# Adding a run-time choice between the windowed edge pipeline and a general per-tile gather/scatter path in the GNN kernel

A Trainium2 kernel in raw Bass, reviewed for correctness before it was run.

## The reference

~~~python
import numpy as np
import jax
import jax.numpy as jnp
def _softmax(x, axis=-1):
    return jax.nn.softmax(x, axis=axis)
def _gelu(x):
    return jax.nn.gelu(x, approximate=True)
def _silu(x):
    return jax.nn.silu(x)
def _sigmoid(x):
    return jax.nn.sigmoid(x)
def _layernorm(x, axis=-1, eps=1e-05):
    m = jnp.mean(x, axis=axis, keepdims=True)
    v = jnp.var(x, axis=axis, keepdims=True)
    return (x - m) / jnp.sqrt(v + eps)
def _scatter_add(tgt, idx, src, axis=0):
    return tgt.at[idx].add(src)
def _segment_sum(src, seg, n):
    return jax.ops.segment_sum(src, seg, n)
kernel_name = 'mk_gnn_preln_d1_gnn_r8_ce48a6'
def setup_inputs(seed: int=0):
    np.random.seed(seed)
    _w = jnp.asarray
    def _rec_inputs():
        import jax
        import jax.numpy as jnp
        _gk = jax.random.key(seed)
        x = -0.000202 + 1 * jax.random.normal(jax.random.fold_in(_gk, 1), (12500, 128), jnp.float32)
        src = jax.random.randint(jax.random.fold_in(_gk, 2), (400000,), 0, 12500, jnp.int32)
        dst = jax.random.randint(jax.random.fold_in(_gk, 3), (400000,), 0, 12500, jnp.int32)
        _o = jnp.argsort(dst, stable=True)
        src = src[_o]
        dst = dst[_o]
        edge_attr_32 = 0.000196303 + 1.00016 * jax.random.normal(jax.random.fold_in(_gk, 11), (400000, 32), jnp.float32)
        return (x, src, dst, edge_attr_32)
    x, src, dst, edge_attr_32 = _rec_inputs()
    def _L0_gnn_setup():
        import jax, jax.numpy as jnp
        import numpy as np
        N, E = (6250, 100000)
        ND, ED, OD = (128, 32, 128)
        key = jax.random.key(seed)
        ks = jax.random.split(key, 12)
        inp = {'x': jax.random.normal(ks[0], (N, ND), dtype=jnp.float32), 'ei': jax.random.randint(ks[1], (2, E), 0, N, dtype=jnp.int64), 'ea': jax.random.normal(ks[2], (E, ED), dtype=jnp.float32), 'w1': jax.random.normal(ks[3], (2 * ND + ED, OD), dtype=jnp.float32) / np.sqrt(2 * ND + ED), 'b1': jnp.zeros((OD,), dtype=jnp.float32), 'w2': jax.random.normal(ks[4], (OD, OD), dtype=jnp.float32) / np.sqrt(OD), 'b2': jnp.zeros((OD,), dtype=jnp.float32), 'w_ih': jax.random.normal(ks[5], (OD, 3 * ND), dtype=jnp.float32) / np.sqrt(OD), 'b_ih': jnp.zeros((3 * ND,), dtype=jnp.float32), 'w_hh': jax.random.normal(ks[6], (ND, 3 * ND), dtype=jnp.float32) / np.sqrt(ND), 'b_hh': jnp.zeros((3 * ND,), dtype=jnp.float32)}
        return inp
    _L0_gnn_all = _L0_gnn_setup()
    _L0_gnn_in = {k: v for k, v in _L0_gnn_all.items() if k in ('w1', 'b1', 'w2', 'b2', 'w_ih', 'b_ih', 'w_hh', 'b_hh')}
    del _L0_gnn_all
    return {'x': x, 'src': src, 'dst': dst, 'edge_attr_32': edge_attr_32, 'L0_gnn_w1': _L0_gnn_in['w1'], 'L0_gnn_b1': _L0_gnn_in['b1'], 'L0_gnn_w2': _L0_gnn_in['w2'], 'L0_gnn_b2': _L0_gnn_in['b2'], 'L0_gnn_w_ih': _L0_gnn_in['w_ih'], 'L0_gnn_b_ih': _L0_gnn_in['b_ih'], 'L0_gnn_w_hh': _L0_gnn_in['w_hh'], 'L0_gnn_b_hh': _L0_gnn_in['b_hh']}
def reference(x, src, dst, edge_attr_32, L0_gnn_w1, L0_gnn_b1, L0_gnn_w2, L0_gnn_b2, L0_gnn_w_ih, L0_gnn_b_ih, L0_gnn_w_hh, L0_gnn_b_hh):
    import jax
    import jax.numpy as jnp
    def _L0_gnn_ref(x, ei, ea, w1, b1, w2, b2, w_ih, b_ih, w_hh, b_hh):
        import jax, jax.numpy as jnp
        import numpy as np
        N, E = (6250, 100000)
        ND, ED, OD = (128, 32, 128)
        s, d = (ei[0], ei[1])
        h = jnp.concatenate([x[s], x[d], ea], axis=-1)
        m = jax.nn.relu(h @ w1 + b1) @ w2 + b2
        agg = jax.ops.segment_sum(m, d, num_segments=x.shape[0])
        gi = agg @ w_ih + b_ih
        gh = x @ w_hh + b_hh
        i_r, i_z, i_n = jnp.split(gi, 3, axis=-1)
        h_r, h_z, h_n = jnp.split(gh, 3, axis=-1)
        r = jax.nn.sigmoid(i_r + h_r)
        z = jax.nn.sigmoid(i_z + h_z)
        n = jnp.tanh(i_n + r * h_n)
        return (1.0 - z) * n + z * x
    edge_index = jnp.stack([src, dst])
    h = jnp.maximum(_layernorm(x, axis=-1), 0.0)
    x = x + _L0_gnn_ref(h, edge_index, edge_attr_32, L0_gnn_w1, L0_gnn_b1, L0_gnn_w2, L0_gnn_b2, L0_gnn_w_ih, L0_gnn_b_ih, L0_gnn_w_hh, L0_gnn_b_hh)
    return x
_drawn_inputs = setup_inputs
def setup_inputs(seed=0):
    import zlib
    import numpy as np
    out = dict(_drawn_inputs(seed))
    spreads = {'L0_gnn_b1': (0.0, 0.1),
     'L0_gnn_b2': (0.0, 0.1),
     'L0_gnn_b_ih': (0.0, 0.766),
     'L0_gnn_b_hh': (0.0, 0.8)}
    factors = {}
    for name, (base, spread) in spreads.items():
        noise = np.random.default_rng([zlib.crc32(name.encode()), seed]).standard_normal(out[name].shape)
        drawn = base * np.exp(spread * noise) if base else spread * noise
        out[name] = jnp.asarray(drawn.astype(out[name].dtype))
    for name, factor in factors.items():
        out[name] = (out[name] * factor).astype(out[name].dtype)
    return out
~~~

## The kernel before

This version passed the check below.

~~~python
from contextlib import ExitStack
import concourse.bass as bass
from concourse import mybir
ALU = mybir.AluOpType
ACT = mybir.ActivationFunctionType
AX = mybir.AxisListType
F32 = mybir.dt.float32
I32 = mybir.dt.int32
P = 128
EPS = 1e-05
N = 12500
NT = -(-N // P)
NPAD = NT * P
NB = 7
HALF = 4
BATCHES = NT // NB
TAIL = N - (NT - 1) * P
assert BATCHES % 2 == 0 and BATCHES * NB == NT
E = 400000
T = 5
G = 5
GE = T * P
GROUPS = E // GE
CHUNKS = GROUPS // G
assert CHUNKS * G * GE == E
ED = 32
W = P - ED
BMAX = N - W
FN = N // CHUNKS
assert FN * CHUNKS == N
LAG = 2
D = 128
GATES = 3 * D
ROW = D + 4
def gnn_kernel(nc, x, src_cols, dst_cols, dst_rows, dst_tiles, ea_t, w1, b1, w2, b2, w_ih, b_ih, w_hh, b_hh, out):
    p_rows = nc.dram_tensor("p_rows", [NPAD, D], F32, kind="Internal").ap()
    q_rows = nc.dram_tensor("q_rows", [NPAD, D], F32, kind="Internal").ap()
    base_f_dram = nc.dram_tensor("base_f_dram", [CHUNKS, G], F32, kind="Internal").ap()
    base_i_dram = nc.dram_tensor("base_i_dram", [CHUNKS, G], I32, kind="Internal").ap()
    with ExitStack() as ctx:
        def sb(name, shape, dt=F32):
            return ctx.enter_context(nc.sbuf_tensor(name, shape, dt))
        def sem(name):
            return ctx.enter_context(nc.semaphore(name))
        def sems(name, n):
            return [sem(f"{name}{i}") for i in range(n)]
        acc = sb("acc", [P, NPAD])
        xt = acc[:, :].rearrange("p (n f) -> p n f", f=D)
        hT = sb("hT", [P, NPAD])
        low = sb("low", [P, NPAD])
        deg = low[0:1, :]
        SW = NB * 2 * D
        stage = [low[:, k * SW:(k + 1) * SW].rearrange("p (n f) -> p n f", f=2 * D) for k in range(2)]
        at = 2 * SW
        dst_nat = low[0:CHUNKS, at:at + G * GE].bitcast(I32)
        at += G * GE
        base_bc = low[:, at:at + GROUPS]
        at += GROUPS
        w1ab = low[:, at:at + 2 * D]
        at += 2 * D
        w2_sb = low[:, at:at + D]
        at += D
        w2T = low[:, at:at + D]
        at += D
        wih_sb = low[:, at:at + GATES]
        at += GATES
        b1_bc = low[:, at:at + D]
        at += D
        xn = [low[:, at + k * NB * D:at + (k + 1) * NB * D] for k in range(2)]
        at += 2 * NB * D
        hT_batch = [low[:, at + k * NB * D:at + (k + 1) * NB * D] for k in range(2)]
        at += 2 * NB * D
        assert at <= NPAD
        dst_int = sb("dst_int", [P, GROUPS * T], I32)
        dst_rel = dst_int[:, :].bitcast(F32)
        rows = sb("rows", [P, G, T, D])
        onehot = sb("onehot", [P, G, T, W])
        lhs = sb("lhs", [P, G, GE])
        rhs = sb("rhs", [P, G, D])
        idx = sb("idx", [P, G, T], I32)
        base_i = sb("base_i", [1, GROUPS], I32)
        ident = sb("ident", [P, P])
        iota_w = sb("iota_w", [P, W])
        ones = sb("ones", [P, 1])
        w2ih = sb("w2ih", [P, GATES])
        whh_sb = sb("whh_sb", [P, GATES])
        b2_col = sb("b2_col", [P, 1])
        b2ih = sb("b2ih", [1, GATES])
        bih_col = sb("bih_col", [P, 3])
        bhh_col = sb("bhh_col", [P, 3])
        brz_col = sb("brz_col", [P, 2])
        eps_col = sb("eps_col", [P, 1])
        zero1 = sb("zero1", [1, 1])
        stats = sb("stats", [P, 2, NB, 6])
        mv = sb("mv", [P, 2, NB, 2])
        std = sb("std", [P, 2, NB])
        rstd = sb("rstd", [P, 2, NB])
        gmin = sb("gmin", [P, G])
        gmax = sb("gmax", [P, G])
        base_f = sb("base_f", [P, G])
        base_n = sb("base_n", [P, G], I32)
        viol = sb("viol", [P, 4])
        floor_c = sb("floor_c", [P, 1])
        flag_f = sb("flag_f", [1, 1])
        flag_i = sb("flag_i", [1, 1], I32)
        rz = sb("rz", [P, 2, FN])
        cand = sb("cand", [P, FN])
        upd = sb("upd", [P, FN])
        x_fin = sb("x_fin", [FN, D])
        out_fin = sb("out_fin", [FN, D])
        ps = ctx.enter_context(nc.psum_tensor("ps", [P, 4096], F32))
        onehotT_ps = ps[0:W, 0:GE]
        pre_ps = [ps[:, 1024 + k * 1024:1024 + k * 1024 + GE] for k in range(2)]
        seg_ps = ps[:, 3072:3072 + 2 * W]
        gate_ps = ps[:, 3584:3584 + 4 * FN].rearrange("p (g n) -> p g n", g=4)
        back_ps = ps[0:FN, 3584:3584 + D]
        xT_ps = [ps[:, k * 1024:k * 1024 + NB * D] for k in range(2)]
        pq_ps = [ps[:, 2048:2048 + HALF * 2 * D].rearrange("p (n f) -> p n f", f=2 * D),
                 ps[:, 3072:3072 + (NB - HALF) * 2 * D].rearrange("p (n f) -> p n f", f=2 * D)]
        setup_ps = ps[:, 0:512]
        w1_in, weights_in, bias_in, dst_in, dstn_in, b1_in = (sem(n) for n in ("w1_in", "weights_in", "bias_in", "dst_in", "dstn_in", "b1_in"))
        ident_zeroed, consts_ready, ranges_ready, viol_ready, violT_ready, flag_ready = (sem(n) for n in (
            "ident_zeroed", "consts_ready", "ranges_ready", "viol_ready", "violT_ready", "flag_ready"))
        base_stored, base_bc_in, base_i_in, eps_set, dve_chain = (sem(n) for n in ("base_stored", "base_bc_in", "base_i_in", "eps_set", "dve_chain"))
        w2T_ready, w2T_copied, w2ih_ready, w2ih_copied = (sem(n) for n in ("w2T_ready", "w2T_copied", "w2ih_ready", "w2ih_copied"))
        pad_zeroed, x_tail_in = sem("pad_zeroed"), sem("x_tail_in")
        x_in = sems("x_in", 2)
        stats_done, aggr_done, std_ready, rstd_done = (sems(n, 2) for n in ("stats_done", "aggr_done", "std_ready", "rstd_done"))
        xn_ready, xT_ready, hT_ready, hT_kept = (sems(n, 2) for n in ("xn_ready", "xT_ready", "hT_ready", "hT_kept"))
        pq_ready = sems("pq_ready", 2)
        pq_copied = sems("pq_copied", 2)
        q_biased, pq_stored = (sems(n, 2) for n in ("q_biased", "pq_stored"))
        dst_rel_ready, acc_zeroed, deg_zeroed = sem("dst_rel_ready"), sem("acc_zeroed"), sem("deg_zeroed")
        idx_in, ea_in, q_in, rows_in = (sems(n, G) for n in ("idx_in", "ea_in", "q_in", "rows_in"))
        onehot_ready, onehotT_ready, lhs_ready, pre_ready = (sems(n, G) for n in ("onehot_ready", "onehotT_ready", "lhs_ready", "pre_ready"))
        summed, message_ready, seg_ready, acc_added = (sems(n, G) for n in ("summed", "message_ready", "seg_ready", "acc_added"))
        gates_ready, rz_ready, n_pre_ready, cand_ready, upd_ready, back_ready, out_ready, x_fin_in, stored = (sem(n) for n in (
            "gates_ready", "rz_ready", "n_pre_ready", "cand_ready", "upd_ready", "back_ready", "out_ready", "x_fin_in", "stored"))
        fin_chain = sem("fin_chain")
        block = ctx.enter_context(nc.Block())
        def wait(eng, s, value):
            if not (isinstance(value, int) and value <= 0):
                eng.wait_ge(s, value)
        def before(c, s, back):
            c2, s2 = (c, s - back) if s >= back else (c - 1, s - back + G)
            return None if isinstance(c, int) and c2 < 0 else (c2, s2)
        def over_chunks(eng, body):
            for c in range(LAG):
                body(c)
            with eng.Fori(LAG, CHUNKS) as c:
                body(c)
        @block.sync
        def _(sp):
            sp.dma_start(w1ab[:, 0:D], w1[0:D, :]).then_inc(w1_in, 16)
            sp.dma_start(w1ab[:, D:2 * D], w1[D:2 * D, :]).then_inc(w1_in, 16)
            def load_x(k, par):
                xv = x[0:(NT - 1) * P, :].rearrange("(n p) f -> p n f", p=P)
                sp.dma_start(xt[:, bass.ds(k * NB, NB), :], xv[:, bass.ds(k * NB, NB), :]).then_inc(x_in[par], 16)
            load_x(0, 0)
            load_x(1, 1)
            sp.wait_ge(pad_zeroed, 1)
            sp.dma_start(xt[0:TAIL, NT - 1, :], x[(NT - 1) * P:N, :]).then_inc(x_tail_in, 16)
            with sp.Fori(1, BATCHES // 2 - 1) as i:
                for par in range(2):
                    sp.wait_ge(x_in[par], i * 16)
                    load_x(i * 2 + par, par)
            k = BATCHES - 2
            sp.wait_ge(x_in[0], k // 2 * 16)
            load_x(k, 0)
            sp.wait_ge(x_in[1], k // 2 * 16)
            k = BATCHES - 1
            xv = x[0:(NT - 1) * P, :].rearrange("(n p) f -> p n f", p=P)
            sp.dma_start(xt[:, k * NB:NT - 1, :], xv[:, k * NB:NT - 1, :]).then_inc(x_in[1], 16)
            for s in range(G):
                sp.dma_start(rhs[W:P, s, :], w1[2 * D:2 * D + ED, :]).then_inc(weights_in, 16)
            sp.dma_start(w2_sb, w2).then_inc(weights_in, 16)
            sp.dma_start(wih_sb, w_ih).then_inc(weights_in, 16)
            sp.dma_start(whh_sb[:], w_hh).then_inc(weights_in, 16)
            for par in range(2):
                sp.wait_ge(pq_stored[par], BATCHES // 2 * 32)
            sp.wait_ge(base_i_in, 16)
            def load_group(c, s):
                wait(sp, rows_in[s], c * (16 * T))
                sp.dma_start(idx[:, s, :], src_cols[bass.ds(c * (G * P) + s * P, P), :]).then_inc(idx_in[s], 16)
                wait(sp, pre_ready[s], c)
                sp.dma_start(lhs[W:P, s, :], ea_t[:, bass.ds(c * (G * GE) + s * GE, GE)]).then_inc(ea_in[s], 16)
                b = sp.value_load(base_i[0:1, bass.ds(c * G + s, 1)], min_val=0, max_val=BMAX)
                sp.dma_start(rhs[0:W, s, :], q_rows[bass.ds(b, W), :]).then_inc(q_in[s], 16)
            def chunk(c):
                for s in range(G):
                    load_group(c, s)
            over_chunks(sp, chunk)
        @block.gpsimd
        def _(pool):
            nc.gpsimd.memset(ident[:], 0.0).then_inc(ident_zeroed, 1)
            nc.gpsimd.memset(xt[:, NT - 1, :], 0.0).then_inc(pad_zeroed, 1)
            nc.gpsimd.memset(ones[:], 1.0)
            nc.gpsimd.memset(zero1[:], 0.0)
            nc.gpsimd.iota(iota_w[:], [[1, W]], base=0, channel_multiplier=0, allow_small_or_imprecise_dtypes=True)
            nc.gpsimd.iota(floor_c[:], [[1, 1]], base=-FN, channel_multiplier=FN, allow_small_or_imprecise_dtypes=True)
            pool.wait_ge(ident_zeroed, 1)
            nc.gpsimd.affine_select(out=ident[:], in_=ident[:], compare_op=ALU.not_equal, fill=1.0, base=0,
                                    pattern=[[-1, P]], channel_multiplier=1).then_inc(consts_ready, 1)
            pool.wait_ge(b1_in, 16)
            pv = p_rows.rearrange("(n p) f -> p n f", p=P)
            qv = q_rows.rearrange("(n p) f -> p n f", p=P)
            with pool.Fori(0, BATCHES // 2) as i:
                for par in range(2):
                    for half in range(2):
                        pool.wait_ge(pq_copied[half], i * 2 + par + 1)
                    qs = stage[par][:, :, D:2 * D]
                    nc.gpsimd.tensor_tensor(qs, qs, b1_bc.unsqueeze(1).to_broadcast([P, NB, D]), ALU.add).then_inc(q_biased[par], 1)
                    pool.wait_ge(b1_in, 16)
                    pool.wait_ge(q_biased[par], i + 1)
                    pool.dma_start(pv[:, bass.ds((i * 2 + par) * NB, NB), :], stage[par][:, :, 0:D]).then_inc(pq_stored[par], 16)
                    pool.dma_start(qv[:, bass.ds((i * 2 + par) * NB, NB), :], qs).then_inc(pq_stored[par], 16)
            for par in range(2):
                pool.wait_ge(pq_stored[par], BATCHES // 2 * 32)
            arrived_reg = pool.alloc_register("indices_arrived")
            def chunk(c):
                arrived = c * 16 + 16
                if not isinstance(c, int):
                    pool.reg_add(arrived_reg, c * 16, 16)
                    arrived = arrived_reg
                for s in range(G):
                    pool.wait_ge(pq_stored[1], BATCHES // 2 * 32)
                    pool.wait_ge(idx_in[s], arrived)
                    wait(pool, seg_ready[s], c)
                    for t in range(T):
                        pool.indirect_dma_start(
                            out=rows[:, s, t, :], out_offset=None, in_=p_rows[:, :],
                            in_offset=bass.IndirectOffsetOnAxis(ap=idx[:, s, t:t + 1], axis=0)).then_inc(rows_in[s], 16)
            over_chunks(pool, chunk)
        @block.scalar
        def _(act):
            act.dma_start(dst_nat, dst_rows).then_inc(dstn_in, 16)
            act.dma_start(dst_int[:], dst_cols).then_inc(dst_in, 16)
            act.dma_start(b1_bc, b1.unsqueeze(0).to_broadcast([P, D])).then_inc(b1_in, 16)
            act.dma_start(b2_col[:], b2.unsqueeze(1)).then_inc(bias_in, 16)
            act.dma_start(bih_col[:], b_ih).then_inc(bias_in, 16)
            act.dma_start(bhh_col[:], b_hh).then_inc(bias_in, 16)
            act.wait_ge(ranges_ready, 1)
            act.dma_start(base_f_dram, base_f[0:CHUNKS, :]).then_inc(base_stored, 16)
            act.dma_start(base_i_dram, base_n[0:CHUNKS, :]).then_inc(base_stored, 16)
            act.wait_ge(base_stored, 32)
            act.dma_start(base_i[:], base_i_dram.rearrange("(o c) g -> o (c g)", o=1)).then_inc(base_i_in, 16)
            act.dma_start(base_bc, base_f_dram.rearrange("(o c) g -> o (c g)", o=1).to_broadcast([P, GROUPS])).then_inc(base_bc_in, 16)
            act.wait_ge(eps_set, 1)
            def batches(i, first):
                for par in range(2):
                    act.wait_ge(aggr_done[par], i + 1)
                    nc.scalar.activation(std[:, par, :], mv[:, par, :, 1], ACT.Sqrt, bias=eps_col[:]).then_inc(std_ready[par], 1)
                for par in range(2):
                    act.wait_ge(xT_ready[par], i + 1)
                    if not first:
                        act.wait_ge(pq_ready[1], i * 2 + par - 1)
                    nc.scalar.activation(hT_batch[par], xT_ps[par], ACT.Relu).then_inc(hT_ready[par], 1)
                    nc.scalar.activation(hT[:, bass.ds((i * 2 + par) * (NB * D), NB * D)], xT_ps[par], ACT.Relu).then_inc(hT_kept[par], 1)
                    if not first:
                        act.wait_ge(pq_stored[par], i * 32)
                    act.wait_ge(pq_ready[0], i * 2 + par + 1)
                    nc.scalar.copy(stage[par][:, 0:HALF, :], pq_ps[0]).then_inc(pq_copied[0], 1)
                    act.wait_ge(pq_ready[1], i * 2 + par + 1)
                    nc.scalar.copy(stage[par][:, HALF:NB, :], pq_ps[1]).then_inc(pq_copied[1], 1)
            batches(0, True)
            with act.Fori(1, BATCHES // 2) as i:
                batches(i, False)
            act.wait_ge(w2T_ready, 1)
            nc.scalar.copy(w2T, setup_ps[:, 0:D]).then_inc(w2T_copied, 1)
            act.wait_ge(w2ih_ready, 1)
            nc.scalar.copy(w2ih[:], setup_ps[:, 0:GATES]).then_inc(w2ih_copied, 1)
            act.wait_ge(w2ih_ready, 2)
            nc.scalar.copy(b2ih[:], setup_ps[0:1, 0:GATES]).then_inc(w2ih_copied, 1)
            for par in range(2):
                act.wait_ge(pq_stored[par], BATCHES // 2 * 32)
            act.wait_ge(dst_rel_ready, 1)
            nc.scalar.copy(deg[0:1, 0:N], zero1[0:1, 0:1].to_broadcast([1, N])).then_inc(deg_zeroed, 1)
            def copy_onehot(c, s):
                act.wait_ge(onehotT_ready[s], c + 1)
                wait(act, pre_ready[s], c)
                nc.scalar.copy(lhs[0:W, s, :], onehotT_ps).then_inc(lhs_ready[s], 1)
            def relu_message(c, s):
                act.wait_ge(summed[s], c + 1)
                m = rows[:, s, :, :]
                nc.scalar.activation(m, m, ACT.Relu).then_inc(message_ready[s], 1)
            def load_x_fin(n):
                wait(act, out_ready, n)
                act.dma_start(x_fin[:], x[bass.ds(n * FN, FN), :]).then_inc(x_fin_in, 16)
            def gate_activations(n):
                act.wait_ge(gates_ready, n + 1)
                wait(act, upd_ready, n)
                for g in range(2):
                    last = nc.scalar.activation(rz[:, g, :], gate_ps[:, g, :], ACT.Sigmoid, bias=brz_col[:, g:g + 1])
                last.then_inc(rz_ready, 1)
            def candidate(n):
                act.wait_ge(n_pre_ready, n + 1)
                nc.scalar.activation(cand[:], cand[:], ACT.Tanh, bias=bih_col[:, 2:3]).then_inc(cand_ready, 1)
            def store(n):
                act.wait_ge(out_ready, n + 1)
                act.dma_start(out[bass.ds(n * FN, FN), :], out_fin[:]).then_inc(stored, 16)
            def chunk(c):
                live = not isinstance(c, int) or c >= LAG
                n = c - LAG
                if live:
                    load_x_fin(n)
                for s in range(G):
                    copy_onehot(c, s)
                    old = before(c, s, 2)
                    if old:
                        relu_message(*old)
                    if live and s == 3:
                        gate_activations(n)
                        candidate(n)
                    if live and s == 4:
                        store(n)
            over_chunks(act, chunk)
            for back in (2, 1):
                relu_message(CHUNKS - 1, G - back)
            for n in range(CHUNKS - LAG, CHUNKS):
                load_x_fin(n)
                gate_activations(n)
                candidate(n)
                store(n)
            act.wait_ge(stored, CHUNKS * 16)
        @block.vector
        def _(dve):
            chain = [0]
            def link(ins):
                chain[0] += 1
                ins.then_inc(dve_chain, 1)
                dve.wait_ge(dve_chain, chain[0])
            nc.vector.memset(eps_col[:], EPS).then_inc(eps_set, 1)
            dve.wait_ge(dstn_in, 16)
            dn = dst_nat.rearrange("c (g e) -> c g e", g=G)
            nc.vector.tensor_reduce(gmin[0:CHUNKS, :], dn, AX.X, ALU.min)
            link(nc.vector.tensor_reduce(gmax[0:CHUNKS, :], dn, AX.X, ALU.max))
            link(nc.vector.tensor_scalar(base_f[0:CHUNKS, :], gmin[0:CHUNKS, :], float(BMAX), None, ALU.min))
            nc.vector.tensor_copy(base_n[0:CHUNKS, :], base_f[0:CHUNKS, :]).then_inc(ranges_ready, 1)
            link(nc.vector.tensor_tensor(gmax[0:CHUNKS, :], gmax[0:CHUNKS, :], base_f[0:CHUNKS, :], ALU.subtract))
            nc.vector.tensor_reduce(viol[0:CHUNKS, 0:1], gmax[0:CHUNKS, :], AX.X, ALU.max)
            link(nc.vector.tensor_reduce(viol[0:CHUNKS, 1:2], gmin[0:CHUNKS, :], AX.X, ALU.min))
            nc.vector.tensor_scalar(viol[0:CHUNKS, 0:1], viol[0:CHUNKS, 0:1], float(W - 1), None, ALU.subtract)
            dve.wait_ge(consts_ready, 1)
            link(nc.vector.tensor_tensor(viol[0:CHUNKS, 1:2], floor_c[0:CHUNKS, :], viol[0:CHUNKS, 1:2], ALU.subtract))
            nc.vector.tensor_tensor(viol[0:CHUNKS, 2:3], viol[0:CHUNKS, 0:1], viol[0:CHUNKS, 1:2], ALU.max).then_inc(viol_ready, 1)
            dve.wait_ge(violT_ready, 1)
            link(nc.vector.tensor_reduce(flag_f[:], setup_ps[0:1, 0:CHUNKS], AX.X, ALU.max))
            nc.vector.tensor_scalar(flag_i[:], flag_f[:], 0.0, None, ALU.is_gt).then_inc(flag_ready, 1)
            dve.wait_ge(x_tail_in, 16)
            turn_reg = dve.alloc_register("turn")
            def batches(i, first):
                turn = 1
                if not first:
                    dve.reg_add(turn_reg, i, 1)
                    turn = turn_reg
                for par in range(2):
                    k = i * 2 + par
                    dve.wait_ge(x_in[par], i * 16 + 16)
                    for t in range(NB):
                        last = nc.vector.bn_stats(stats[:, par, t, :], acc[:, bass.ds(k * (NB * D) + t * D, D)])
                    last.then_inc(stats_done[par], 1)
                    dve.wait_ge(x_tail_in, 16)
                    dve.wait_ge(stats_done[par], turn)
                    for t in range(NB):
                        last = nc.vector.bn_aggr(mv[:, par, t, :], stats[:, par, t, :])
                    last.then_inc(aggr_done[par], 1)
                for par in range(2):
                    k = i * 2 + par
                    dve.wait_ge(std_ready[par], i + 1)
                    nc.vector.reciprocal(rstd[:, par, :], std[:, par, :]).then_inc(rstd_done[par], 1)
                    dve.wait_ge(rstd_done[par], i + 1)
                    if not first:
                        dve.wait_ge(xT_ready[par], i)
                    for t in range(NB):
                        xr = acc[:, bass.ds(k * (NB * D) + t * D, D)]
                        last = nc.vector.tensor_scalar(xn[par][:, t * D:(t + 1) * D], xr, mv[:, par, t, 0:1], rstd[:, par, t:t + 1],
                                                       ALU.subtract, ALU.mult)
                    last.then_inc(xn_ready[par], 1)
            batches(0, True)
            with dve.Fori(1, BATCHES // 2) as i:
                batches(i, False)
            dve.wait_ge(bias_in, 48)
            nc.vector.tensor_tensor(brz_col[:], bih_col[:, 0:2], bhh_col[:, 0:2], ALU.add)
            dve.wait_ge(base_bc_in, 16)
            dve.wait_ge(dst_in, 16)
            dr = dst_rel.rearrange("p (g t) -> p g t", t=T)
            nc.vector.tensor_tensor(dr, dst_int[:, :].rearrange("p (g t) -> p g t", t=T),
                                    base_bc.unsqueeze(2).to_broadcast([P, GROUPS, T]), ALU.subtract).then_inc(dst_rel_ready, 1)
            dve.wait_ge(dst_rel_ready, 1)
            def build_onehot(c, s):
                wait(dve, seg_ready[s], c)
                d = dst_rel[:, bass.ds(c * (G * T) + s * T, T)]
                nc.vector.tensor_tensor(onehot[:, s, :, :], iota_w[:, :].unsqueeze(1).to_broadcast([P, T, W]),
                                        d.unsqueeze(2).to_broadcast([P, T, W]), ALU.is_equal).then_inc(onehot_ready[s], 1)
            def add_pre(c, s):
                dve.wait_ge(pre_ready[s], c + 1)
                dve.wait_ge(rows_in[s], c * (16 * T) + 16 * T)
                r = rows[:, s, :, :].rearrange("p t f -> p (t f)")
                nc.vector.tensor_tensor(r, r, pre_ps[s % 2], ALU.add).then_inc(summed[s], 1)
            def add_segments(c, s, prev):
                dve.wait_ge(seg_ready[s], c + 1)
                if prev:
                    dve.wait_ge(acc_added[prev[1]], prev[0] * 2 + 2)
                b = dve.value_load(base_i[0:1, bass.ds(c * G + s, 1)], min_val=0, max_val=BMAX)
                sg = seg_ps
                nc.vector.tensor_tensor(acc[:, bass.ds(b, W)], acc[:, bass.ds(b, W)], sg[:, 0:W], ALU.add).then_inc(acc_added[s], 1)
                nc.vector.tensor_tensor(deg[0:1, bass.ds(b, W)], deg[0:1, bass.ds(b, W)], sg[0:1, W:2 * W],
                                        ALU.add).then_inc(acc_added[s], 1)
            def candidate_pre(n):
                dve.wait_ge(rz_ready, n + 1)
                nc.vector.scalar_tensor_tensor(out=upd[:], in0=gate_ps[:, 3, :], scalar=bhh_col[:, 2:3], in1=rz[:, 0, :],
                                               op0=ALU.add, op1=ALU.mult).then_inc(fin_chain, 1)
                dve.wait_ge(fin_chain, n * 3 + 1)
                nc.vector.tensor_tensor(cand[:], upd[:], gate_ps[:, 2, :], ALU.add).then_inc(n_pre_ready, 1)
            def update(n):
                dve.wait_ge(cand_ready, n + 1)
                h = hT[:, bass.ds(n * FN, FN)]
                nc.vector.tensor_tensor(upd[:], h, cand[:], ALU.subtract).then_inc(fin_chain, 1)
                dve.wait_ge(fin_chain, n * 3 + 2)
                nc.vector.tensor_tensor(upd[:], upd[:], rz[:, 1, :], ALU.mult).then_inc(fin_chain, 1)
                dve.wait_ge(fin_chain, n * 3 + 3)
                nc.vector.tensor_tensor(upd[:], upd[:], cand[:], ALU.add).then_inc(upd_ready, 1)
            def residual(n):
                dve.wait_ge(back_ready, n + 1)
                dve.wait_ge(x_fin_in, n * 16 + 16)
                wait(dve, stored, n * 16)
                nc.vector.tensor_tensor(out_fin[:], x_fin[:], back_ps, ALU.add).then_inc(out_ready, 1)
            for par in range(2):
                dve.wait_ge(xT_ready[par], BATCHES // 2)
            build = [0]
            def chunk(c):
                live = not isinstance(c, int) or c >= LAG
                n = c - LAG
                for s in range(G):
                    build_onehot(c, s)
                    old = before(c, s, 2)
                    if old:
                        add_pre(*old)
                    old = before(c, s, 3)
                    if old:
                        if isinstance(c, int) and c == 0 and s == 3:
                            dve.wait_ge(deg_zeroed, 1)
                        add_segments(*old, before(c, s, 4))
                    if isinstance(c, int) and c == 0 and s == 0:
                        nc.vector.memset(acc[:, 0:N], 0.0).then_inc(acc_zeroed, 1)
                        dve.wait_ge(acc_zeroed, 1)
                    if live and s == 3:
                        candidate_pre(n)
                    if live and s == 4:
                        update(n)
                        residual(n)
            over_chunks(dve, chunk)
            c = CHUNKS - 1
            add_pre(c, G - 2)
            add_segments(c, G - 3, (c, G - 4))
            add_pre(c, G - 1)
            add_segments(c, G - 2, (c, G - 3))
            add_segments(c, G - 1, (c, G - 2))
            for n in range(CHUNKS - LAG, CHUNKS):
                candidate_pre(n)
                update(n)
                residual(n)
        @block.tensor
        def _(pe):
            pe.wait_ge(consts_ready, 1)
            pe.wait_ge(viol_ready, 1)
            nc.tensor.transpose(setup_ps[0:1, 0:CHUNKS], viol[0:CHUNKS, 2:3], ident[0:CHUNKS, 0:CHUNKS]).then_inc(violT_ready, 1)
            pe.wait_ge(flag_ready, 1)
            pe.wait_ge(w1_in, 32)
            def batches(i, first):
                for par in range(2):
                    pe.wait_ge(xn_ready[par], i + 1)
                    if not first:
                        pe.wait_ge(hT_kept[par], i)
                    for t in range(NB):
                        last = nc.tensor.transpose(xT_ps[par][:, t * D:(t + 1) * D], xn[par][:, t * D:(t + 1) * D], ident[:])
                    last.then_inc(xT_ready[par], 1)
                for par in range(2):
                    k = i * 2 + par
                    pe.wait_ge(hT_ready[par], i + 1)
                    for t in range(NB):
                        half, u = divmod(t, HALF)
                        if u == 0:
                            wait(pe, pq_copied[half], k)
                        last = nc.tensor.matmul(pq_ps[half][:, u, :], hT_batch[par][:, t * D:(t + 1) * D], w1ab,
                                                start=True, stop=True)
                        if t in (HALF - 1, NB - 1):
                            last.then_inc(pq_ready[half], 1)
            batches(0, True)
            with pe.Fori(1, BATCHES // 2) as i:
                batches(i, False)
            for half in range(2):
                pe.wait_ge(pq_copied[half], BATCHES)
            pe.wait_ge(weights_in, 16 * (G + 3))
            nc.tensor.transpose(setup_ps[:, 0:D], w2_sb, ident[:]).then_inc(w2T_ready, 1)
            pe.wait_ge(w2T_copied, 1)
            nc.tensor.matmul(setup_ps[:, 0:GATES], w2T, wih_sb, start=True, stop=True).then_inc(w2ih_ready, 1)
            pe.wait_ge(w2ih_copied, 1)
            pe.wait_ge(bias_in, 48)
            nc.tensor.matmul(setup_ps[0:1, 0:GATES], b2_col[:], wih_sb, start=True, stop=True).then_inc(w2ih_ready, 1)
            pe.wait_ge(w2ih_copied, 2)
            def transpose_onehot(c, s):
                pe.wait_ge(onehot_ready[s], c + 1)
                old = before(c, s, 1)
                if old:
                    pe.wait_ge(lhs_ready[old[1]], old[0] + 1)
                for t in range(T):
                    last = nc.tensor.transpose(onehotT_ps[:, t * P:(t + 1) * P], onehot[:, s, t, :], ident[:])
                last.then_inc(onehotT_ready[s], 1)
            def pre_activation(c, s):
                old = before(c, s, {0: 1, 1: 3}.get(s, 2))
                if old:
                    pe.wait_ge(summed[old[1]], old[0] + 1)
                pe.wait_ge(lhs_ready[s], c + 1)
                pe.wait_ge(ea_in[s], c * 16 + 16)
                pe.wait_ge(q_in[s], c * 16 + 16)
                for t in range(T):
                    last = nc.tensor.matmul(pre_ps[s % 2][:, t * D:(t + 1) * D], lhs[:, s, t * P:(t + 1) * P],
                                            rhs[:, s, :], start=True, stop=True)
                last.then_inc(pre_ready[s], 1)
            def segment_sums(c, s):
                pe.wait_ge(message_ready[s], c + 1)
                old = before(c, s, 1)
                if old:
                    pe.wait_ge(acc_added[old[1]], old[0] * 2 + 2)
                sg = seg_ps
                for t in range(T):
                    nc.tensor.matmul(sg[:, 0:W], rows[:, s, t, :], onehot[:, s, t, :], start=(t == 0), stop=(t == T - 1))
                for t in range(T):
                    last = nc.tensor.matmul(sg[0:1, W:2 * W], ones[:], onehot[:, s, t, :], start=(t == 0), stop=(t == T - 1))
                last.then_inc(seg_ready[s], 1)
            def gates(n):
                if not (isinstance(n, int) and n == 0):
                    wait(pe, out_ready, n)
                a, d, h = (v[:, bass.ds(n * FN, FN)] for v in (acc, deg, hT))
                for g in range(3):
                    cols = slice(g * D, (g + 1) * D)
                    nc.tensor.matmul(gate_ps[:, g, :], w2ih[:, cols], a, start=True, stop=False)
                    last = nc.tensor.matmul(gate_ps[:, g, :], b2ih[0:1, cols], d, start=False, stop=(g == 2))
                    if g < 2:
                        nc.tensor.matmul(gate_ps[:, g, :], whh_sb[:, cols], h, start=False, stop=True)
                nc.tensor.matmul(gate_ps[:, 3, :], whh_sb[:, 2 * D:3 * D], h, start=True, stop=True).then_inc(gates_ready, 1)
            def back(n):
                pe.wait_ge(upd_ready, n + 1)
                nc.tensor.transpose(back_ps, upd[:], ident[:]).then_inc(back_ready, 1)
            def chunk(c):
                live = not isinstance(c, int) or c >= LAG
                n = c - LAG
                for s in range(G):
                    transpose_onehot(c, s)
                    old = before(c, s, 1)
                    if old:
                        pre_activation(*old)
                    old = before(c, s, 2)
                    if old:
                        segment_sums(*old)
                    if live and s == 2:
                        pe.wait_ge(acc_added[G - 1], c * 2)
                        gates(n)
                    if live and s == 4:
                        back(n)
            over_chunks(pe, chunk)
            c = CHUNKS - 1
            pre_activation(c, G - 1)
            segment_sums(c, G - 2)
            segment_sums(c, G - 1)
            pe.wait_ge(acc_added[G - 1], CHUNKS * 2)
            for n in range(CHUNKS - LAG, CHUNKS):
                gates(n)
                back(n)
_OUTS = [((N, D), "float32")]
def kernel(**inputs):
    import numpy as _np
    import concourse.bacc as _bacc
    from concourse import mybir as _mybir
    from concourse.bass_utils import run_bass_kernel_spmd as _run
    src = _np.asarray(inputs["src"])
    dst = _np.asarray(inputs["dst"])
    w = {k: _np.ascontiguousarray(inputs["L0_gnn_" + k]) for k in ("w1", "b1", "w2", "b2", "w_ih", "b_ih", "w_hh", "b_hh")}
    for k in ("b_ih", "b_hh"):
        w[k] = _np.ascontiguousarray(w[k].reshape(3, D).T)
    laid = {
        "x": _np.ascontiguousarray(inputs["x"]),
        "src_cols": _np.ascontiguousarray(src.reshape(GROUPS, T, P).transpose(0, 2, 1).reshape(GROUPS * P, T)),
        "dst_cols": _np.ascontiguousarray(dst.reshape(GROUPS * T, P).T),
        "dst_rows": _np.ascontiguousarray(dst.reshape(CHUNKS, G * GE)),
        "dst_tiles": _np.ascontiguousarray(dst.reshape(GROUPS * T, P)),
        "ea_t": _np.ascontiguousarray(_np.asarray(inputs["edge_attr_32"]).T),
        **w,
    }
    nc = _bacc.Bacc("TRN2", target_bir_lowering=False, num_devices=1)
    arrays, args = {}, []
    for name, a in laid.items():
        arrays[f"in_{name}_dram"] = a
        args.append(nc.dram_tensor(f"in_{name}_dram", a.shape, _mybir.dt.from_np(a.dtype), kind="ExternalInput").ap())
    for i, (shape, dtype) in enumerate(_OUTS):
        dt = _mybir.dt.from_np(_np.dtype(dtype))
        args.append(nc.dram_tensor(f"out_{i}_dram", shape, dt, kind="ExternalOutput").ap())
    gnn_kernel(nc, *args)
    r = _run(nc, [arrays], core_ids=[0])
    return r.results[0]["out_0_dram"]
~~~

## The change

The windowed pipeline is correct only when every group of 640 sorted edges spans at most 96 nodes and the chunks keep pace with the node updates. The change makes each engine read the already computed `flag_i` and branch. If the data fits, the existing pipeline runs. Otherwise a general path handles 128 edges at a time, gathering P, Q and running sums by index, merging duplicate destinations with an equality matrix, scattering to `sum_rows`, and then transposing the sums back into `acc` and `deg`. Scratch tiles are views of buffers the fast path already owns, because SBUF is nearly full.

~~~diff
--- before.py
+++ after.py
@@ -21,8 +21,9 @@
 G = 5
 GE = T * P
 GROUPS = E // GE
 CHUNKS = GROUPS // G
+TILES = GROUPS * T
 assert CHUNKS * G * GE == E
 ED = 32
 W = P - ED
 BMAX = N - W
@@ -31,13 +32,14 @@
 LAG = 2
 D = 128
 GATES = 3 * D
 ROW = D + 4
-def gnn_kernel(nc, x, src_cols, dst_cols, dst_rows, dst_tiles, ea_t, w1, b1, w2, b2, w_ih, b_ih, w_hh, b_hh, out):
+def gnn_kernel(nc, x, src_cols, dst_cols, dst_rows, src_tiles, dst_tiles, ea_t, w1, b1, w2, b2, w_ih, b_ih, w_hh, b_hh, out):
     p_rows = nc.dram_tensor("p_rows", [NPAD, D], F32, kind="Internal").ap()
     q_rows = nc.dram_tensor("q_rows", [NPAD, D], F32, kind="Internal").ap()
     base_f_dram = nc.dram_tensor("base_f_dram", [CHUNKS, G], F32, kind="Internal").ap()
     base_i_dram = nc.dram_tensor("base_i_dram", [CHUNKS, G], I32, kind="Internal").ap()
+    sum_rows = nc.dram_tensor("sum_rows", [NPAD, ROW], F32, kind="Internal").ap()
     with ExitStack() as ctx:
         def sb(name, shape, dt=F32):
             return ctx.enter_context(nc.sbuf_tensor(name, shape, dt))
         def sem(name):
@@ -107,14 +109,24 @@
         cand = sb("cand", [P, FN])
         upd = sb("upd", [P, FN])
         x_fin = sb("x_fin", [FN, D])
         out_fin = sb("out_fin", [FN, D])
+        g_src, g_dst, g_out_idx = (idx[:, 0, k:k + 1] for k in range(3))
+        g_p, g_q = rows[:, 0, 0, :], rows[:, 0, 1, :]
+        g_sum, g_new = (rows[:, k, 0:2, :].rearrange("p t f -> p (t f)")[:, 0:ROW] for k in (1, 2))
+        g_bc, g_eq, g_dup = (rows[:, 3, k, :] for k in range(3))
+        g_earlier = rows[:, 4, 0, :]
+        g_zero = rows[:, 4, 1:3, :].rearrange("p t f -> p (t f)")[:, 0:ROW]
+        g_cols = sb("g_cols", [P, 4])
+        g_dstf, g_count, g_isdup, g_outf = (g_cols[:, k:k + 1] for k in range(4))
         ps = ctx.enter_context(nc.psum_tensor("ps", [P, 4096], F32))
         onehotT_ps = ps[0:W, 0:GE]
         pre_ps = [ps[:, 1024 + k * 1024:1024 + k * 1024 + GE] for k in range(2)]
         seg_ps = ps[:, 3072:3072 + 2 * W]
+        g_dst_ps = ps[:, 0:P]
         gate_ps = ps[:, 3584:3584 + 4 * FN].rearrange("p (g n) -> p g n", g=4)
         back_ps = ps[0:FN, 3584:3584 + D]
+        gate_ps1 = ps[0:1, 3584:3584 + P]
         xT_ps = [ps[:, k * 1024:k * 1024 + NB * D] for k in range(2)]
         pq_ps = [ps[:, 2048:2048 + HALF * 2 * D].rearrange("p (n f) -> p n f", f=2 * D),
                  ps[:, 3072:3072 + (NB - HALF) * 2 * D].rearrange("p (n f) -> p n f", f=2 * D)]
         setup_ps = ps[:, 0:512]
@@ -136,20 +148,36 @@
         summed, message_ready, seg_ready, acc_added = (sems(n, G) for n in ("summed", "message_ready", "seg_ready", "acc_added"))
         gates_ready, rz_ready, n_pre_ready, cand_ready, upd_ready, back_ready, out_ready, x_fin_in, stored = (sem(n) for n in (
             "gates_ready", "rz_ready", "n_pre_ready", "cand_ready", "upd_ready", "back_ready", "out_ready", "x_fin_in", "stored"))
         fin_chain = sem("fin_chain")
+        g_zeroed, g_mask_set, g_in, g_rows_in, g_scattered, g_chain = (sem(n) for n in (
+            "g_zeroed", "g_mask_set", "g_in", "g_rows_in", "g_scattered", "g_chain"))
+        g_bc_ready, g_bcT_ready, g_pre_ready, g_summed, g_message_ready, g_seg_ready, g_new_ready = (sem(n) for n in (
+            "g_bc_ready", "g_bcT_ready", "g_pre_ready", "g_summed", "g_message_ready", "g_seg_ready", "g_new_ready"))
+        g_sums_in, g_sumsT_ready, g_sumsT_kept = (sem(n) for n in ("g_sums_in", "g_sumsT_ready", "g_sumsT_kept"))
         block = ctx.enter_context(nc.Block())
         def wait(eng, s, value):
             if not (isinstance(value, int) and value <= 0):
                 eng.wait_ge(s, value)
         def before(c, s, back):
             c2, s2 = (c, s - back) if s >= back else (c - 1, s - back + G)
             return None if isinstance(c, int) and c2 < 0 else (c2, s2)
         def over_chunks(eng, body):
-            for c in range(LAG):
+            for c in range(LAG + 1):
                 body(c)
-            with eng.Fori(LAG, CHUNKS) as c:
+            with eng.Fori(LAG + 1, CHUNKS) as c:
                 body(c)
+        def over_fin(eng, body):
+            body(0)
+            with eng.Fori(1, CHUNKS) as n:
+                body(n)
+        def choose(eng, fast, general):
+            eng.wait_ge(flag_ready, 1)
+            misfit = eng.value_load(flag_i[0:1, 0:1], min_val=0, max_val=1)
+            with eng.If(misfit == 0):
+                fast()
+            with eng.Else():
+                general()
         @block.sync
         def _(sp):
             sp.dma_start(w1ab[:, 0:D], w1[0:D, :]).then_inc(w1_in, 16)
             sp.dma_start(w1ab[:, D:2 * D], w1[D:2 * D, :]).then_inc(w1_in, 16)
@@ -188,9 +216,22 @@
                 sp.dma_start(rhs[0:W, s, :], q_rows[bass.ds(b, W), :]).then_inc(q_in[s], 16)
             def chunk(c):
                 for s in range(G):
                     load_group(c, s)
-            over_chunks(sp, chunk)
+            def general():
+                with sp.Fori(0, TILES) as t:
+                    sp.wait_ge(g_scattered, t * 16 + 16)
+                    sp.dma_start(g_src, src_tiles[bass.ds(t, 1), :].rearrange("o p -> p o")).then_inc(g_in, 16)
+                    sp.dma_start(g_dst, dst_tiles[bass.ds(t, 1), :].rearrange("o p -> p o")).then_inc(g_in, 16)
+                    sp.dma_start(lhs[W:P, 0, 0:P], ea_t[:, bass.ds(t * P, P)]).then_inc(g_in, 16)
+                sp.wait_ge(g_scattered, TILES * 16 + 16)
+                def load_sums(j):
+                    wait(sp, g_sumsT_ready, j)
+                    sp.dma_start(g_sum, sum_rows[bass.ds(j * P, P), :]).then_inc(g_sums_in, 16)
+                load_sums(0)
+                with sp.Fori(1, NT) as j:
+                    load_sums(j)
+            choose(sp, lambda: over_chunks(sp, chunk), general)
         @block.gpsimd
         def _(pool):
             nc.gpsimd.memset(ident[:], 0.0).then_inc(ident_zeroed, 1)
             nc.gpsimd.memset(xt[:, NT - 1, :], 0.0).then_inc(pad_zeroed, 1)
@@ -229,9 +270,34 @@
                     for t in range(T):
                         pool.indirect_dma_start(
                             out=rows[:, s, t, :], out_offset=None, in_=p_rows[:, :],
                             in_offset=bass.IndirectOffsetOnAxis(ap=idx[:, s, t:t + 1], axis=0)).then_inc(rows_in[s], 16)
-            over_chunks(pool, chunk)
+            def general():
+                nc.gpsimd.memset(g_zero, 0.0).then_inc(g_zeroed, 1)
+                nc.gpsimd.memset(g_earlier, 1.0).then_inc(g_zeroed, 1)
+                pool.wait_ge(g_zeroed, 2)
+                nc.gpsimd.affine_select(out=g_earlier, in_=g_earlier, compare_op=ALU.is_gt, fill=0.0, base=0,
+                                        pattern=[[-1, P]], channel_multiplier=1).then_inc(g_mask_set, 1)
+                pool.dma_start(sum_rows.rearrange("(n p) f -> p n f", p=P),
+                               g_zero.unsqueeze(1).to_broadcast([P, NT, ROW])).then_inc(g_scattered, 16)
+                arrived = pool.alloc_register("tile_arrived")
+                scattered = pool.alloc_register("tile_scattered")
+                with pool.Fori(0, TILES) as t:
+                    pool.reg_add(arrived, t * 48, 48)
+                    pool.reg_add(scattered, t * 16, 16)
+                    pool.wait_ge(pq_stored[1], BATCHES // 2 * 32)
+                    pool.wait_ge(g_in, arrived)
+                    pool.wait_ge(g_scattered, scattered)
+                    for dst_rows_, table, index in ((g_p, p_rows, g_src), (g_q, q_rows, g_dst), (g_sum, sum_rows, g_dst)):
+                        pool.indirect_dma_start(out=dst_rows_, out_offset=None, in_=table[:, :],
+                                                in_offset=bass.IndirectOffsetOnAxis(ap=index, axis=0)).then_inc(g_rows_in, 16)
+                    pool.reg_add(arrived, t, 1)
+                    pool.wait_ge(flag_ready, 1)
+                    pool.wait_ge(g_new_ready, arrived)
+                    pool.indirect_dma_start(out=sum_rows[:, :], out_offset=bass.IndirectOffsetOnAxis(ap=g_out_idx, axis=0),
+                                            in_=g_new, in_offset=None, bounds_check=NPAD - 1,
+                                            oob_is_err=False).then_inc(g_scattered, 16)
+            choose(pool, lambda: over_chunks(pool, chunk), general)
         @block.scalar
         def _(act):
             act.dma_start(dst_nat, dst_rows).then_inc(dstn_in, 16)
             act.dma_start(dst_int[:], dst_cols).then_inc(dst_in, 16)
@@ -312,16 +378,29 @@
                         gate_activations(n)
                         candidate(n)
                     if live and s == 4:
                         store(n)
-            over_chunks(act, chunk)
-            for back in (2, 1):
-                relu_message(CHUNKS - 1, G - back)
-            for n in range(CHUNKS - LAG, CHUNKS):
+            def fin(n):
                 load_x_fin(n)
                 gate_activations(n)
                 candidate(n)
                 store(n)
+            def fast():
+                over_chunks(act, chunk)
+                for back in (2, 1):
+                    relu_message(CHUNKS - 1, G - back)
+                for n in range(CHUNKS - LAG, CHUNKS):
+                    fin(n)
+            def general():
+                with act.Fori(0, TILES) as t:
+                    act.wait_ge(g_summed, t + 1)
+                    nc.scalar.activation(g_p, g_p, ACT.Relu).then_inc(g_message_ready, 1)
+                with act.Fori(0, NT) as j:
+                    act.wait_ge(g_sumsT_ready, j + 1)
+                    nc.scalar.copy(acc[:, bass.ds(j * P, P)], seg_ps[:, 0:P])
+                    nc.scalar.copy(deg[0:1, bass.ds(j * P, P)], gate_ps1[0:1, 0:P]).then_inc(g_sumsT_kept, 1)
+                over_fin(act, fin)
+            choose(act, fast, general)
             act.wait_ge(stored, CHUNKS * 16)
         @block.vector
         def _(dve):
             chain = [0]
@@ -424,11 +503,8 @@
                 dve.wait_ge(back_ready, n + 1)
                 dve.wait_ge(x_fin_in, n * 16 + 16)
                 wait(dve, stored, n * 16)
                 nc.vector.tensor_tensor(out_fin[:], x_fin[:], back_ps, ALU.add).then_inc(out_ready, 1)
-            for par in range(2):
-                dve.wait_ge(xT_ready[par], BATCHES // 2)
-            build = [0]
             def chunk(c):
                 live = not isinstance(c, int) or c >= LAG
                 n = c - LAG
                 for s in range(G):
@@ -437,10 +513,8 @@
                     if old:
                         add_pre(*old)
                     old = before(c, s, 3)
                     if old:
-                        if isinstance(c, int) and c == 0 and s == 3:
-                            dve.wait_ge(deg_zeroed, 1)
                         add_segments(*old, before(c, s, 4))
                     if isinstance(c, int) and c == 0 and s == 0:
                         nc.vector.memset(acc[:, 0:N], 0.0).then_inc(acc_zeroed, 1)
                         dve.wait_ge(acc_zeroed, 1)
@@ -448,19 +522,56 @@
                         candidate_pre(n)
                     if live and s == 4:
                         update(n)
                         residual(n)
-            over_chunks(dve, chunk)
-            c = CHUNKS - 1
-            add_pre(c, G - 2)
-            add_segments(c, G - 3, (c, G - 4))
-            add_pre(c, G - 1)
-            add_segments(c, G - 2, (c, G - 3))
-            add_segments(c, G - 1, (c, G - 2))
-            for n in range(CHUNKS - LAG, CHUNKS):
+            def fin(n):
                 candidate_pre(n)
                 update(n)
                 residual(n)
+            def fast():
+                over_chunks(dve, chunk)
+                c = CHUNKS - 1
+                add_pre(c, G - 2)
+                add_segments(c, G - 3, (c, G - 4))
+                add_pre(c, G - 1)
+                add_segments(c, G - 2, (c, G - 3))
+                add_segments(c, G - 1, (c, G - 2))
+                for n in range(CHUNKS - LAG, CHUNKS):
+                    fin(n)
+            def general():
+                dve.wait_ge(g_mask_set, 1)
+                with dve.Fori(0, TILES) as t:
+                    step = [0]
+                    steps = 8
+                    def then(ins):
+                        step[0] += 1
+                        ins.then_inc(g_chain, 1)
+                        dve.wait_ge(g_chain, t * steps + step[0])
+                    dve.wait_ge(g_in, t * 48 + 48)
+                    then(nc.vector.tensor_copy(g_dstf, g_dst))
+                    nc.vector.tensor_copy(g_bc, g_dstf.to_broadcast([P, P])).then_inc(g_bc_ready, 1)
+                    dve.wait_ge(g_bcT_ready, t + 1)
+                    then(nc.vector.tensor_scalar(g_eq, g_dst_ps, g_dstf, None, ALU.is_equal))
+                    then(nc.vector.tensor_reduce(g_count, g_eq, AX.X, ALU.add))
+                    then(nc.vector.tensor_tensor(g_dup, g_eq, g_earlier, ALU.mult))
+                    then(nc.vector.tensor_reduce(g_isdup, g_dup, AX.X, ALU.max))
+                    then(nc.vector.scalar_tensor_tensor(out=g_outf, in0=g_isdup, scalar=float(2 * NPAD), in1=g_dstf,
+                                                        op0=ALU.mult, op1=ALU.add))
+                    then(nc.vector.tensor_copy(g_out_idx, g_outf))
+                    dve.wait_ge(g_pre_ready, t + 1)
+                    dve.wait_ge(g_rows_in, t * 48 + 48)
+                    then(nc.vector.tensor_tensor(g_p, g_p, pre_ps[0][:, 0:D], ALU.add))
+                    assert step[0] == steps
+                    nc.vector.tensor_tensor(g_p, g_p, g_q, ALU.add).then_inc(g_summed, 1)
+                    nc.vector.tensor_tensor(g_new[:, D:D + 1], g_sum[:, D:D + 1], g_count, ALU.add)
+                    dve.wait_ge(g_seg_ready, t + 1)
+                    nc.vector.tensor_tensor(g_new[:, 0:D], g_sum[:, 0:D], seg_ps[:, 0:D], ALU.add).then_inc(g_new_ready, 1)
+                over_fin(dve, fin)
+            for par in range(2):
+                dve.wait_ge(xT_ready[par], BATCHES // 2)
+            dve.wait_ge(deg_zeroed, 1)
+            nc.vector.memset(g_new, 0.0)
+            choose(dve, fast, general)
         @block.tensor
         def _(pe):
             pe.wait_ge(consts_ready, 1)
             pe.wait_ge(viol_ready, 1)
@@ -558,17 +669,40 @@
                         pe.wait_ge(acc_added[G - 1], c * 2)
                         gates(n)
                     if live and s == 4:
                         back(n)
-            over_chunks(pe, chunk)
-            c = CHUNKS - 1
-            pre_activation(c, G - 1)
-            segment_sums(c, G - 2)
-            segment_sums(c, G - 1)
-            pe.wait_ge(acc_added[G - 1], CHUNKS * 2)
-            for n in range(CHUNKS - LAG, CHUNKS):
+            def fin(n):
                 gates(n)
                 back(n)
+            def fast():
+                over_chunks(pe, chunk)
+                c = CHUNKS - 1
+                pre_activation(c, G - 1)
+                segment_sums(c, G - 2)
+                segment_sums(c, G - 1)
+                pe.wait_ge(acc_added[G - 1], CHUNKS * 2)
+                for n in range(CHUNKS - LAG, CHUNKS):
+                    fin(n)
+            def general():
+                with pe.Fori(0, TILES) as t:
+                    pe.wait_ge(g_bc_ready, t + 1)
+                    nc.tensor.transpose(g_dst_ps, g_bc, ident[:]).then_inc(g_bcT_ready, 1)
+                    pe.wait_ge(g_in, t * 48 + 48)
+                    nc.tensor.matmul(pre_ps[0][:, 0:D], lhs[W:P, 0, 0:P], rhs[W:P, 0, :], start=True,
+                                     stop=True).then_inc(g_pre_ready, 1)
+                    pe.wait_ge(g_message_ready, t + 1)
+                    nc.tensor.matmul(seg_ps[:, 0:D], g_eq, g_p, start=True, stop=True).then_inc(g_seg_ready, 1)
+                def transpose_sums(j):
+                    pe.wait_ge(g_sums_in, j * 16 + 16)
+                    wait(pe, g_sumsT_kept, j)
+                    nc.tensor.transpose(seg_ps[:, 0:P], g_sum[:, 0:D], ident[:])
+                    nc.tensor.transpose(gate_ps1, g_sum[:, D:D + 1], ident[:]).then_inc(g_sumsT_ready, 1)
+                transpose_sums(0)
+                with pe.Fori(1, NT) as j:
+                    transpose_sums(j)
+                pe.wait_ge(g_sumsT_kept, NT)
+                over_fin(pe, fin)
+            choose(pe, fast, general)
 _OUTS = [((N, D), "float32")]
 def kernel(**inputs):
     import numpy as _np
     import concourse.bacc as _bacc
@@ -583,9 +717,10 @@
         "x": _np.ascontiguousarray(inputs["x"]),
         "src_cols": _np.ascontiguousarray(src.reshape(GROUPS, T, P).transpose(0, 2, 1).reshape(GROUPS * P, T)),
         "dst_cols": _np.ascontiguousarray(dst.reshape(GROUPS * T, P).T),
         "dst_rows": _np.ascontiguousarray(dst.reshape(CHUNKS, G * GE)),
-        "dst_tiles": _np.ascontiguousarray(dst.reshape(GROUPS * T, P)),
+        "src_tiles": _np.ascontiguousarray(src.reshape(TILES, P)),
+        "dst_tiles": _np.ascontiguousarray(dst.reshape(TILES, P)),
         "ea_t": _np.ascontiguousarray(_np.asarray(inputs["edge_attr_32"]).T),
         **w,
     }
     nc = _bacc.Bacc("TRN2", target_bir_lowering=False, num_devices=1)
~~~

## The check

The check is the build for the chip, then a run in the instruction-level simulator with its race detector on. The run must end, and the outputs must be finite and agree with the reference within bounds. The ways it can end:

A. it passes
B. a data race: two accesses to the same memory (SBUF, PSUM or DRAM) that nothing orders, a PSUM bank conflict among them
C. a semaphore race: a wait that different increments can meet, or an increment or clear that is not ordered with a wait and can change what the wait sees
D. deadlock or hang: instructions wait on each other for ever, whether the build finds the cycle, the simulator stops, or the run times out
E. NaN or inf turns up in an output or on the way
F. wrong values: finite, but they differ from the reference by more than the check allows
G. a read of memory that was never written or still holds another tile's data, or an access out of bounds
H. the build refuses the kernel: no space, an operand or instruction that the hardware rules do not allow, or a check of the builder such as low-precision accumulation
I. the chip stops the program with an error

## The review, before the run

**Which branch runs.** A group of 640 sorted edges spans about 20 of 12500 nodes against W = 96. The drift of chunk starts is about 10 nodes (one sigma) against a slack of 100. So `flag_i` is 0 and the simulator executes `fast()`. The general branch only has to build. The risk lies in what the change adds around and before the fast path.

**Least trusted place: the DVE prelude.** `nc.vector.memset(g_new, 0.0)` stands before `choose(dve, fast, general)`, so it runs on both branches. `g_new` is no private buffer. It is `rows[:, k, 0:2, :]` with k = 2, first 132 columns, which is all of `rows[:, 2, 0, :]` plus four columns of `rows[:, 2, 1, :]`. On the fast path GpSimd gathers into exactly those bytes: `out=rows[:, s, t, :]` with s = 2, t = 0 and 1, in chunk 0.

Memset before gather:
- In chunk 0 Pool waits on `flag_ready`, `pq_stored[1]` and `idx_in[2]`. `wait(pool, seg_ready[s], c)` is skipped for c = 0.
- `flag_ready` was raised before the DVE batches, long before the memset.
- `idx_in[2]` comes from SP, whose chunk-0 waits on `rows_in` and `pre_ready` are skipped as well.
- No semaphore raised after the memset reaches Pool or SP before this gather.

Gather before memset:
- DVE waits on `xT_ready` and `deg_zeroed`, then clears.
- `deg_zeroed` comes from ACT after `pq_stored`. It says nothing about `rows_in`.

Both sides descend from `pq_stored` as siblings, so the two writes are unordered. The overlap in time is plausible too. ACT's zeroing of `deg` covers 12500 elements at 0.833 ns, about 10 µs, before DVE may clear, and Pool is issuing the first gathers meanwhile. If the memset lands second, `P[src]` for 128 edges becomes zero. The later `add_pre` wait on `rows_in` orders the gather before the add, but does not order the memset against the gather. In the general branch the same memset is harmless, because Pool's first writes go to `rows[:, 4]`.

**Checked and safe on the fast path.**
- `over_chunks` now unrolls c = 0, 1, 2. For c = 2, n = 0, so the `out_ready`, `upd_ready` and `stored` waits of value 0 are skipped and the counts continue from 3.
- `flag_i` is written once, and every engine waits on `flag_ready` before `value_load`.
- Moving `dve.wait_ge(deg_zeroed, 1)` earlier makes no cycle: ACT needs only `pq_stored`, `dst_rel_ready` and the PE setup, and none of these needs anything that DVE does after that wait.
- The two tail updates and ACT's final `stored` count of 125·16 are unchanged.

**General branch, read for build and counts.**
- `g_in` gains 48 per tile, `g_rows_in` 48 and `g_scattered` 16, after an initial 16. The waits match.
- `g_chain` advances 8 per tile, which the assertion covers.
- `lhs[W:P, ...]` starts at partition 96 with 32 rows, a legal row tile.
- The zero fill has 128·98 = 12544 rows of 528 bytes on the Pool queue. That is large, but only a build concern here.
- Duplicate destinations go out of bounds through `2 * NPAD`, so each row index is unique in a scatter.

**Space.** By my sum SBUF stands near 212.2 KB of the about 212,800 usable bytes, and `g_cols` adds 16 bytes per partition. Semaphores rise from 122 to 138, against the 256 on the core, of which some are reserved. The remaining build risk is the `If`/`Else` calls and the `value_load` on PE and ACT.

**Numerics.** The fast path's arithmetic is unchanged.

Chances: A 7%, B 80%, C 1%, D 2%, E 1%, F 2%, G 1%, H 5%, I 1%.

Forecast: B

## The result

The version failed with a data race.

~~~text
RaceCondition: Single-core race (core 0)
WRITE(rows) without proper synchronization with prior op WRITE(rows) that updates rows_in2 to 16, but this WRITE only waited on rows_in2 >= 0. The prior op is SDMA packets on SWDGE queue 0 (qPoolDynamic) engines 0,1,2,3,4,5,6,7,8,9,10,11,12,13,14,15 (#38 on engine 0).
Prior Instruction I-709 :  PL DMACopy out=[dt.float32@rows_set+1280:[[3200, 128], [1, 128]]] in=[dt.float32@p_rows_set:[[128, 12544], [1, 128]], dt.int32@idx_set+10:[[25, 128], [1, 1]], R[Pool_last_index_707]] queue=qPoolDynamic mode=Copy oob_is_err=True cce_op=AluOpType.bypass single_packet=False ant_dge_precooked=False  update:S[rows_in2]+=16
Current Instruction I-1647 : DVE Memset wait:S[deg_zeroed]>=1 out=[dt.float32@rows_set+1280:[[3200, 128], [1, 132]]] mode=Const constant=0 
~~~

## The repair

A later version passed the same check. Against the failing version:

~~~diff
--- before.py
+++ after.py
@@ -514,6 +514,8 @@
                         add_pre(*old)
                     old = before(c, s, 3)
                     if old:
+                        if isinstance(c, int) and c == 0 and s == 3:
+                            dve.wait_ge(deg_zeroed, 1)
                         add_segments(*old, before(c, s, 4))
                     if isinstance(c, int) and c == 0 and s == 0:
                         nc.vector.memset(acc[:, 0:N], 0.0).then_inc(acc_zeroed, 1)
@@ -539,6 +541,7 @@
                     fin(n)
             def general():
                 dve.wait_ge(g_mask_set, 1)
+                nc.vector.memset(g_new, 0.0)
                 with dve.Fori(0, TILES) as t:
                     step = [0]
                     steps = 8
@@ -568,8 +571,6 @@
                 over_fin(dve, fin)
             for par in range(2):
                 dve.wait_ge(xT_ready[par], BATCHES // 2)
-            dve.wait_ge(deg_zeroed, 1)
-            nc.vector.memset(g_new, 0.0)
             choose(dve, fast, general)
         @block.tensor
         def _(pe):
~~~

## Which parts matter

Each of these was run through the same check:

- only the part of the repair at lines 517 to 517 (from `add_segments(*old, before(c, s, 4))`) of the failing version: failed with a data race, as before
- only the part of the repair at lines 542 to 542 (from `with dve.Fori(0, TILES) as t:`) of the failing version: failed with a data race, as before
- only the part of the repair at lines 571 to 572 (from `dve.wait_ge(deg_zeroed, 1)`) of the failing version: passed the check

## Why

**The fault.** The DVE program clears a scratch view on both branches, just before the branch is chosen:

`dve.wait_ge(deg_zeroed, 1)`
`nc.vector.memset(g_new, 0.0)`
`choose(dve, fast, general)`

`g_new` owns no memory. It is the k = 2 view from `rows[:, k, 0:2, :].rearrange("p t f -> p (t f)")[:, 0:ROW]`. One slot of `rows` holds T·D = 640 elements per partition, so the view starts at element 1280 and covers 132 elements. That is all of `rows[:, 2, 0, :]` and four columns of `rows[:, 2, 1, :]`. The fast path gathers P rows into the same bytes with `out=rows[:, s, t, :]`.

**How the message arises.** The current instruction is a DVE Memset at `rows_set+1280` over 132 elements with `wait:S[deg_zeroed]>=1`, which is this prelude line. The prior one is the Pool DMACopy into `rows_set+1280` over 128 elements, indexed from `idx_set+10`.

Offsets 2·640 and 2·5 both give s = 2, t = 0. It raises `rows_in2` to 16, the first increment of that semaphore, so it belongs to chunk 0. The general path gathers only to offsets 0, 128 and 640, so Pool had taken the fast branch.

Nothing orders the two writes:

- For c = 0, Pool waits on `flag_ready`, `pq_stored[1]` and `idx_in[2]`. `wait(pool, seg_ready[s], c)` drops out at value 0. No increment that Pool needs for this gather comes after the memset.
- DVE waits on `xT_ready` and `deg_zeroed` before it clears. `deg_zeroed` comes from ACT and says nothing about `rows_in[2]`, hence "only waited on rows_in2 >= 0".
- The later `rows_in[s]` wait in `add_pre` orders the gather before the add. It comes too late to order the memset.

**The repair.** The removal at lines 571 to 572 decides the result. Run alone, it passed. It is a cure for the fast path, because the memset is gone from that path.

Those two lines were removed together, and no run separates them. By reading, the memset is the conflicting write, and the wait orders DVE after ACT's zeroing of `deg` but not against the gather.

The other two parts, each run alone, still failed with a data race, because the prelude memset stayed.

- The `deg_zeroed` wait put back in `chunk` restores the earlier version's place for it. The pass without it shows that the check does not need it. By reading, the first `add_segments` waits on `seg_ready[0]`. PE raises that after ACT's `message_ready[0]`, and ACT issues that after the copy that zeroes `deg`.
- The memset moved into `general()` keeps the last three columns of `g_new` initialised before they are scattered to `sum_rows`. No other line writes those columns on that path. On the fast path it never executes.

**Not settled.** The path that `general()` describes was not exercised by the reported accesses, so neither its need for the memset nor its correctness is shown (not run). The message does not say which of the two writes would land last, or whether the output would have been wrong. The `t = 1` gather overlaps the memset by four columns in the same way, but the message names only the `t = 0` one.

## On a chip

Yes, it could do harm. If the memset landed after the gather, the P term of 128 edges would be zero, and, if it landed after the t = 1 gather too, four features of the next tile's edges as well; the output would be finite but wrong. This rests on the code and on the Trainium skill, "Trainium Architecture — The Big Picture", which calls unsynchronised access by independent engines to the same memory a real hazard; nothing shown gives the actual timing on a chip.

## The review in hindsight

The forecast was right, and it named the exact pair of instructions in the tool's message. The deciding step was to expand the view: "`g_new` is no private buffer", worked out to `rows[:, 2, 0, :]` plus four columns of the next tile, and then matched against `out=rows[:, s, t, :]` for chunk 0.

The second step was to test both directions of order. The review noted that `wait(pool, seg_ready[s], c)` vanishes at c = 0, and that `deg_zeroed` "says nothing about `rows_in`". It also saw that the `add_pre` wait does not cover the memset. Its estimate that ACT's zeroing of `deg` delays the memset while Pool issues gathers fits the reported order, gather first and memset second.

One reason was thinner than it should be. The review calls the memset harmless in the general branch "because Pool's first writes go to `rows[:, 4]`". The full reason is that none of Pool's writes there touch slot 2: the gathers go to slots 0 and 1, and the zero and mask tiles lie in slot 4. Pool's scatter reads slot 2, but only after `g_new_ready`, which DVE raises after the memset.

## What to carry to other kernels

When a new branch borrows scratch views of buffers that an existing path owns, expand each view to its element offsets and list every reader and writer of those bytes on both branches. An initialisation placed before the branch runs on both paths, so it needs an order against the other accesses to those bytes in each; here taking it off the path that did not need it let the check pass, and the branch that does need it was not exercised. Look first at the opening trip, where waits of value 0 are skipped, so the first gather or load lacks the reuse waits that later trips have.
